# A change to a kernel

A Trainium2 kernel in raw Bass. Each change is traced through the code before it is run; then its result is given, and at the end why.

## The inputs

From the reference program:

~~~python
kernel_name = 'mk_gps_d1_gnn_r8_0c7856'
~~~

The reference program's inputs, by name, type and shape:

~~~text
x: float32 [1250, 1024]
src: int32 [40000]
dst: int32 [40000]
L0_gnn_W: float32 [1024, 1024]
L0_gnn_b: float32 [1024]
L0_mix_w_qkv: float32 [1024, 3072]
L0_mix_b_qkv: float32 [3072]
L0_mix_w_proj: float32 [1024, 1024]
L0_mix_b_proj: float32 [1024]
L0_ffn_w_gate: float32 [384, 1024]
L0_ffn_w_up: float32 [384, 1024]
L0_ffn_w_down: float32 [1024, 384]
~~~

## The kernel

This version passes the check below. Parts that the changes do not touch are left out, as marked.

~~~python
from contextlib import ExitStack
import concourse.bass as bass
from concourse import mybir
F32 = mybir.dt.float32
F32R = mybir.dt.float32r
F16 = mybir.dt.float16
BF16 = mybir.dt.bfloat16
I32 = mybir.dt.int32
ALU = mybir.AluOpType
ACT = mybir.ActivationFunctionType
AX = mybir.AxisListType
ds = bass.ds
# ... lines 13 to 16 left out
def gps_layer(nc, x, src, dst, w_gnn, b_gnn, w_qkv, b_qkv, w_proj, b_proj, w_gate, w_up, w_down, out):
    N, D = x.shape
    P = 125
    T = N // P
    KD = D // 128
    E = src.shape[0]
    Q = 4
    G = E // (P * Q)
    HC = 512
    NH, HD = 16, 64
    HK = HC // 2
    NPAIR = NH // 2
    I = w_up.shape[0]
    KI = I // 128
    CW = 418
    CS = (N - CW) // 2
    NC = 3
# ... lines 34 to 48 left out
    def pack(at, end, *tensors):
        made = []
        for name, shape, dt in tensors:
            made.append(place(name, shape, dt, at))
            at += size(shape, dt)
        assert at <= end, (tensors[0][0], at - end)
        return made
    RX = region(T * D * 4)
    R1 = region(T * D * 4)
    R2 = region(T * D * 4)
    RA = region(size([P, T, N], F32))
    RW = region(2 * KD * HC * 4)
    end = top[0]
# ... lines 62 to 73 stand in the diff
    (xTh, xTl, RK, L) = pack(R2, RW,
        ("xTh", [128, KD, N], F32R), ("xTl", [128, KD, N], F32R),
        ("RK", [128, 2, 2, HC], F32),
        ("L", [128, NPAIR // 2, 128], F32))
    (WAh, WAl) = pack(RW, end, ("WAh", [128, KD, HC], F32R), ("WAl", [128, KD, HC], F32R))
# ... lines 79 to 89 stand in the diff
        ("tmp", [P, 4, HK], F32))
    (Q0h, Q0l) = pack(RX, R1, ("Q0h", [128, NPAIR // 2, N], F32R), ("Q0l", [128, NPAIR // 2, N], F32R))
    (Q1h, Q1l) = pack(R1, R2, ("Q1h", [128, NPAIR // 2, N], F32R), ("Q1l", [128, NPAIR // 2, N], F32R))
    QS = [(Q0h, Q0l), (Q1h, Q1l)]
    (Q0u, Q0v) = pack(RX, R1, ("Q0u", [128, NPAIR // 2, N], F32), ("Q0v", [128, NPAIR // 2, N], F32))
    (Q1u, Q1v) = pack(R1, R2, ("Q1u", [128, NPAIR // 2, N], F32), ("Q1v", [128, NPAIR // 2, N], F32))
    QF = [(Q0u, Q0v), (Q1u, Q1v)]
    (MBh, MBl, xs, bp) = pack(R2, RA, ("MBh", [128, NPAIR, HC], F32R), ("MBl", [128, NPAIR, HC], F32R),
        ("xs", [P, 3, HC], F32), ("bp", [P, HC], F32))
    MS = [(place("MAh", [128, NPAIR, HC], F32R, RW), place("MAl", [128, NPAIR, HC], F32R, RW + KD * HC * 4)), (MBh, MBl)]
    Ar = place("Ar", [P, T, N], F32R, RA)
    X1 = place("X1", [P, T, D], F32, R2)
    HS = [pack(r, r + T * D * 4, (f"hs{n}h", [P, T, HC], F32R), (f"hs{n}l", [P, T, HC], F32R)) for n, r in enumerate((RX, R1))]
    hr = place("hr", [P, 8, HC], F32, RW)
    x2 = place("x2", [P, T, D], F32, RX)
# ... lines 105 to 111 left out
    ident = place("ident", [128, 128], F32)
    KVB = place("KVB", [128, NPAIR, 128], F32)
    mask = place("mask", [128, 128], F32)
    ones = place("ones", [128, 2], F32)
    b8 = place("b8", [KD, 128], F32, R2 + 16384)
    bq = place("bq", [128, KD], F32)
# ... lines 118 to 122 left out
    bnd = place("bnd", [1, 3 * T + 2], I32)
# ... lines 124 to 128 left out
    A_d = nc.dram_tensor("A_d", [N, N], F32, kind="Internal").ap()
    h_d = nc.dram_tensor("h_d", [N, D], F32, kind="Internal").ap()
    y_d = nc.dram_tensor("y_d", [N, D], F32, kind="Internal").ap()
    W_d = nc.dram_tensor("W_d", [3, 2, 128, 3 * D], F32, kind="Internal").ap()
    s1 = small[0:P, 0:T]; negm = small[0:P, T:2 * T]; s2 = small[0:P, 2 * T:3 * T]
    rstd = small[0:P, 3 * T:4 * T]; nmr = small[0:P, 4 * T:5 * T]
    deg = small[0:P, 5 * T:6 * T]; dis = small[0:P, 6 * T:7 * T]
    mhalf = small[0:P, 7 * T:8 * T]
    var2 = small[0:P, 8 * T:9 * T]; rstd2 = small[0:P, 9 * T:10 * T]
    nmr2 = small[0:P, 10 * T:11 * T]; m2 = small[0:P, 11 * T:12 * T]
    amax = small[:, 120:140]
    gmax = small[:, 140:150]
    sc = small[:, 150:170]
# ... lines 142 to 149 stand in the diff
        bank = [ctx.enter_context(nc.psum_tensor(f"bank{i}", [128, 512], F32)) for i in range(8)]
        def sem(name):
            return ctx.enter_context(nc.semaphore(name))
        s_consts = sem("consts")
        s_ld_e = sem("ld_e")
        s_ld_x = sem("ld_x")
        s_ld_bq = sem("ld_bq")
        s_ef = sem("ef")
        s_cmm_ready = sem("cmm_ready")
        s_e_tr = sem("e_tr")
        s_eT_ready = sem("eT_ready")
        s_rng_mm = sem("rng_mm")
# ... lines 162 to 168 stand in the diff
        s_self_loops = sem("self_loops")
        s_d_acc = sem("d_acc")
        s_a_st = sem("a_st")
        s_deg_mm = sem("deg_mm")
        s_deg_cp = sem("deg_cp")
        s_dmax = sem("dmax")
        s_dmax_all = sem("dmax_all")
        s_flag = sem("flag")
# ... lines 177 to 181 left out
        s_xn_ready = sem("xn_ready")
        s_tr_mm = sem("tr_mm")
        s_tr_hi = sem("tr_hi")
        s_tr_lo = sem("tr_lo")
# ... lines 186 to 191 left out
        s_f_st = sem("f_st")
# ... lines 193 to 202 left out
        s_sp_lo = sem("sp_lo")
        s_ld_bk = sem("ld_bk")
        s_kv_free = sem("kv_free")
        s_kv_mm = sem("kv_mm")
        s_kv_raw = sem("kv_raw")
        s_kv_er = sem("kv_er")
        s_kv_ready = sem("kv_ready")
        s_kvt_mm = sem("kvt_mm")
        s_kvt_a = sem("kvt_a")
        s_kvt_d = sem("kvt_d")
        s_q_mm = sem("q_mm")
        s_q_e = sem("q_e")
        s_q_r = sem("q_r")
# ... lines 216 to 223 left out
        s_m_mm = sem("m_mm")
# ... lines 225 to 237 left out
        s_ld_x1 = sem("ld_x1")
# ... lines 239 to 280 left out
        s_ld_k = [s_ld_k0, s_ld_k1]
# ... lines 282 to 285 left out
        def cols(h):
            return slice(HC * h, HC * (h + 1))
        def f32(t):
            return t.bitcast(F32)
        @block.sync
        def _(sp):
            wk = w_qkv.rearrange("(k p) n -> p k n", p=128)
            wp = w_proj.rearrange("(k p) n -> p k n", p=128)
            for i, e in enumerate((dst, src)):
                sp.dma_start(Ei[:, i, :], e.rearrange("(g p) -> g p", p=Q * P)).then_inc(s_ld_e, 16)
            sp.dma_start(b8[:], b_qkv[0:D].rearrange("(k p) -> k p", p=128)).then_inc(s_ld_bq, 16)
            sp.dma_start(X[:], x.rearrange("(t p) d -> p t d", p=P)).then_inc(s_ld_x, 16)
            sp.wait_ge(s_xn_ready, T)
            sp.dma_start(bg[:], b_gnn.partition_broadcast(P)).then_inc(s_ld_bg, 16)
            down = w_down.rearrange("(p a) i -> p (a i)", p=128)
            for n in range(GJ + FJ):
                f = n - GJ
                if f < 0:
                    to, rows = wr[:, n % 2, :], w_gnn[128 * n:128 * (n + 1), :]
                elif f < 3:
                    to, rows = fr[:, f % 2, :], down[:, D * f:D * (f + 1)]
# ... lines 307 to 312 stand in the diff
            sp.wait_ge(s_a_st, 16 * T)
            for n in range(32):
                c, kp = divmod(n, 4)
                if n >= 2 and n - 2 < 24:
                    sp.wait_ge(s_sp_lo, n - 1)
                elif n >= 2:
                    sp.wait_ge(s_m_mm, 2 * (n - 2 - 24 + 1))
                for half in range(2):
                    if c < 4:
                        w = wk[:, 2 * kp:2 * kp + 2, D * (1 + half) + HK * c:D * (1 + half) + HK * (c + 1)]
                    else:
                        c0 = HC * (c % 2) + HK * half
                        w = (wk if c < 6 else wp)[:, 2 * kp:2 * kp + 2, c0:c0 + HK]
                    sp.dma_start(RK[:, n % 2, :, HK * half:HK * (half + 1)], w).then_inc(s_ld_k[n % 2], 16)
                if n == 3:
                    sp.wait_ge(s_f_st, 32 * FJ)
                    sp.dma_start(bkv[:], b_qkv[D:3 * D].partition_broadcast(P)).then_inc(s_ld_bk, 16)
            xt = x.rearrange("(t p) d -> t p d", p=P)
            yt = y_d.rearrange("(t p) d -> t p d", p=P)
            ht = h_d.rearrange("(t p) d -> t p d", p=P)
            sp.wait_ge(s_q_mm, NQ)
            sp.dma_start(bp[:], b_proj[cols(0)].partition_broadcast(P)).then_inc(s_ld_bp, 16)
            for i in range(3):
                sp.dma_start(xs[:, i, :], xt[i][:, cols(0)]).then_inc(s_xs[i], 16)
            sp.wait_ge(s_m_mm, 2 * NPAIR)
            sp.dma_start(Ar[:].bitcast(F32), A_d.rearrange("(t p) n -> p t n", p=P)).then_inc(s_ld_a, 16)
            def gnn_features(n):
                if n >= 8:
                    sp.wait_ge(s_hs_lo, n - 7)
                sp.dma_start(hr[:, n % 8, :], ht[n % T][:, cols(n // T)]).then_inc(s_hr[n % 8], 16)
            for i in range(3, 2 * T):
                if i == T:
                    sp.wait_ge(s_p_ev, T)
                    sp.dma_start(bp[:], b_proj[cols(1)].partition_broadcast(P)).then_inc(s_ld_bp, 16)
                if i == T + 4:
                    sp.wait_ge(s_p_mm, T)
                    for n in range(4):
                        sp.wait_ge(s_hst[n], 16 * 5)
                    for n in range(8):
                        gnn_features(n)
                sp.wait_ge(s_ys[i % 3], 16 * (i // 3))
                sp.dma_start(xs[:, i % 3, :], xt[i % T][:, cols(i // T)]).then_inc(s_xs[i % 3], 16)
# ... lines 355 to 363 stand in the diff
            sp.wait_ge(s_xq_mm, 3 * KD)
            for part, t in enumerate((Wgh, Wgl)):
                sp.dma_start(f32(t[:].rearrange("p k n -> p (k n)")), W_d[1, part]).then_inc(s_ld_wg, 16)
            sp.wait_ge(s_u_mm, 2 * KI * NC)
            for part, t in enumerate((Wdh, Wdl)):
                sp.dma_start(f32(t[:].rearrange("p k n -> p (k n)")), W_d[0, part]).then_inc(s_ld_wd, 16)
            ot = out.rearrange("(t p) d -> t p d", p=P)
            for t in range(T):
                sp.wait_ge(s_dn_ev, 2 * (t + 1))
                sp.dma_start(ot[t], X1[:, t, :]).then_inc(s_stored, 16)
            sp.wait_ge(s_stored, 16 * T)
        @block.gpsimd
        def _(pool):
# ... lines 377 to 393 left out
            const(pool.affine_select(out=ident[:], in_=ident[:], compare_op=ALU.not_equal, fill=1.0, base=0, pattern=[[-1, 128]], channel_multiplier=1))
# ... lines 395 to 400 left out
            pool.wait_ge(s_consts, CONSTS)
            pool.wait_ge(s_sum2, T)
            pool.tensor_scalar(s2, s2, 1.0 / D, 1e-5, ALU.mult, ALU.add).then_inc(s_pchain, 1)
            pool.wait_ge(s_pchain, 1)
            pool.tensor_tensor(rstd, s2, mhalf, ALU.pow).then_inc(s_pchain, 1)
# ... lines 406 to 422 stand in the diff
            pool.partition_all_reduce(gmax[:, 8:9], gmax[:, 9:10], 128, bass.bass_isa.ReduceOp.max).then_inc(s_dmax_all, 1)
            ht = h_d.rearrange("(t p) d -> t p d", p=P)
            for i in range(2 * T):
                pool.wait_ge(s_h_b, i + 1)
                pool.dma_start(ht[i % T][:, cols(i // T)], hst[:, i % 4, :]).then_inc(s_hst[i % 4], 16)
                n = AFTER.get(i, 0)
                if n >= GJ:
                    f = n - GJ
                    pool.wait_ge(s_wt_hi, 2 * (n + 1))
                    pool.wait_ge(s_wt_lo, 2 * (n + 1))
                    for part, t in enumerate((FSh, FSl)):
                        if f < 3:
                            to = W_d[0, part][:, D * f:D * (f + 1)].rearrange("p (k n) -> p k n", n=128)
                        else:
                            w, a = divmod(f - 3, KI)
                            to = W_d[1 + w, part].rearrange("p (k n) -> p k n", n=I)[:, :, 128 * a:128 * (a + 1)]
                        pool.dma_start(to, f32(t[:])).then_inc(s_f_st, 16)
            def lows(i):
                half, c, m = i // (4 * NC), i // 4 % NC, i % 4
# ... lines 442 to 445 left out
            for i in range(NQ):
                half, c, m = i // (4 * NC), i // 4 % NC, i % 4
# ... lines 448 to 467 left out
        def _(act):
            act.wait_ge(s_ld_x, 16)
            act.wait_ge(s_consts, CONSTS)
            for t in range(T):
                act.activation(xn[:, t, :], X[:, t, :], ACT.Copy, accum_out=s1[:, t:t + 1]).then_inc(s_sum1, 1)
            act.wait_ge(s_sum1, T)
            act.activation(negm, s1, ACT.Copy, scale=-1.0 / D).then_inc(s_mean1, 1)
            act.wait_ge(s_mean1, 1)
            for t in range(T):
                act.activation(xn[:, t, :], X[:, t, :], ACT.Square, bias=negm[:, t:t + 1], accum_out=s2[:, t:t + 1]).then_inc(s_sum2, 1)
            act.wait_ge(s_rstd_ready, 1)
            for t in range(T):
                act.activation(xn[:, t, :], X[:, t, :], ACT.Identity, scale=rstd[:, t:t + 1], bias=nmr[:, t:t + 1]).then_inc(s_xn_ready, 1)
            for t in range(T):
                act.wait_ge(s_a_mm, t + 1)
# ... lines 483 to 495 stand in the diff
                    b = 4 * (u % 2)
                    ps = bank[4 + u % 4][:, :].rearrange("p (k n) -> p k n", n=128)
                    act.wait_ge(s_wt_mm, u + 1)
                    if n < GJ:
                        h, a = divmod(n, 4)
                        act.activation(WS[1 - h][0][:, b:b + 4, 128 * a:128 * (a + 1)], ps, ACT.Copy).then_inc(s_wt_hi, 1)
                    else:
                        if u % 2 == 0 and n > GJ:
                            act.wait_ge(s_f_st, 32 * (n - GJ))
                        act.activation(FSh[:, b:b + 4, :], ps, ACT.Copy).then_inc(s_wt_hi, 1)
            def split_high(n, to, waits):
                act.wait_ge(s_ld_k[n % 2], waits)
                act.activation(WS[to][0][:, 2 * (n % 4):2 * (n % 4) + 2, :], RK[:, n % 2, :, :], ACT.Copy).then_inc(s_sp_hi, 1)
# ... lines 509 to 517 left out
            with act.Fori(0, 2) as jj:
                for par in range(2):
                    j = jj * 2 + par
                    for t in range(T):
# ... lines 522 to 525 left out
                        if t % 2 == 1 and t < 8:
                            kp = t // 2
# ... lines 528 to 538 left out
            def finish_query(i):
                half, c, m = i // (4 * NC), i // 4 % NC, i % 4
# ... lines 541 to 544 left out
            def query_high(i):
                half, c, m = i // (4 * NC), i // 4 % NC, i % 4
# ... lines 547 to 550 left out
            for i in range(NQ):
                half, c, m = i // (4 * NC), i // 4 % NC, i % 4
# ... lines 553 to 590 left out
            for g in range(2):
                for i in range(KI):
                    for c in range(NC):
                        o = (CW - CS) * (c > 0)
                        act.wait_ge(s_u_mm, n + 1)
                        act.activation((up, gate)[g][:, i, CS * c + o:CS * c + CW], bank[n % 4][:, o:CW], ACT.Copy, scale=sc[:, 0:1]).then_inc(s_u_ev, 1)
# ... lines 597 to 600 left out
            for k in range(KI):
                act.activation(oh[:, k, :], gate[:, k, :], ACT.Copy, bias=-MAGIC).then_inc(s_o_hi, 1)
        @block.vector
        def _(dve):
            dve.wait_ge(s_ld_e, 16 * 2)
            dve.wait_ge(s_consts, CONSTS)
            for i in range(2):
                dve.tensor_copy(Ef[:, i, :], Ei[:, i, :]).then_inc(s_ef, 1)
            dve.wait_ge(s_ef, 2)
            dve.tensor_reduce(cmm[:, 0:1], Ef[:, 0, :], AX.X, ALU.min).then_inc(s_cmm_ready, 1)
            dve.tensor_reduce(cmm[:, 1:2], Ef[:, 0, :], AX.X, ALU.max).then_inc(s_cmm_ready, 1)
# ... lines 612 to 617 stand in the diff
            dve.scalar_tensor_tensor(out=ov[:], in0=bank[1][0:T, 0:G], scalar=tb[:, 0:1], in1=ovt[:], op0=ALU.is_ge, op1=ALU.mult).then_inc(s_rng_ready, 1)
            dve.wait_ge(s_rng_ready, 2)
            dve.tensor_tensor(rev[:], ov[:], rev[:], ALU.mult).then_inc(s_rng_ready, 1)
            dve.tensor_tensor(gp1[:], ov[:], gp1[:], ALU.mult).then_inc(s_rng_ready, 1)
            dve.wait_ge(s_rng_ready, 4)
            dve.tensor_reduce(tl[:, 0:1], rev[:], AX.X, ALU.max).then_inc(s_rng_ready, 1)
            dve.tensor_reduce(tl[:, 1:2], gp1[:], AX.X, ALU.max).then_inc(s_rng_ready, 1)
            dve.wait_ge(s_rng_ready, 6)
            dve.tensor_scalar(tl[:, 2:3], tl[:, 0:1], -1.0, float(G), ALU.mult, ALU.add).then_inc(s_rng_ready, 1)
            dve.wait_ge(s_rng_ready, 7)
            dve.tensor_scalar(tl[:, 3:4], tl[:, 2:3], float(G - 2), None, ALU.min).then_inc(s_rng_ready, 1)
            dve.wait_ge(s_rng_ready, 8)
            dve.tensor_scalar(tl[:, 4:5], tl[:, 3:4], 2.0, None, ALU.add).then_inc(s_rng_ready, 1)
# ... lines 631 to 637 left out
            dve.tensor_tensor(ov[0:1, 0:T], ovt[0:1, 0:T], ovt[0:1, T:2 * T], ALU.subtract).then_inc(s_rng_ready, 1)
            dve.tensor_copy(bnd[0:1, T:3 * T], ovt[0:1, T:3 * T]).then_inc(s_bnd_ready, 1)
            dve.wait_ge(s_rng_ready, 13)
            dve.tensor_scalar(bnd[0:1, 0:T], ov[0:1, 0:T], float(G), None, ALU.add).then_inc(s_bnd_ready, 1)
            dve.wait_ge(s_bnd_ready, 2)
            dve.sem_inc(s_oh_free, Q)
            dve.sem_inc(s_a_ev, 2)
            dve.sem_inc(s_kvt_a, 4)
            dve.sem_inc(s_kvt_d, 2)
            dve.wait_ge(s_eT_ready, 2)
            with dve.Fori(0, T) as t:
                first = dve.value_load(bnd[0:1, ds(t, 1)], min_val=0, max_val=2 * G)
                begin = dve.value_load(bnd[0:1, ds(t + T, 1)], min_val=0, max_val=G * T)
                last = dve.value_load(bnd[0:1, ds(t + 2 * T, 1)], min_val=2, max_val=G * T)
                with dve.Fori(begin, last) as step:
# ... lines 653 to 675 stand in the diff
                i.then_inc(s_fq, 1)
                dve.wait_ge(s_fq, cq[0])
            def quantise_weight(n):
                w = fr[:, n % 2, :]
                w3 = w.rearrange("p (b e) -> p b e", e=BLK)
                dve.wait_ge(s_ld_j[n % 2], 16 * (n // 2 + 1))
                link(dve.tensor_reduce(wmx[:, 0, :], w3, AX.X, ALU.max, apply_absolute_value=True))
                link(dve.tensor_scalar(wmx[:, 0, :], wmx[:, 0, :], 1.0 / WMAX, FLOOR, ALU.mult, ALU.max))
                link(dve.reciprocal(wmx[:, 1, :], wmx[:, 0, :]))
                link(dve.tensor_tensor(w3, w3, wmx[:, 1, :].unsqueeze(2).to_broadcast([128, NB, BLK]), ALU.mult))
                link(dve.tensor_scalar(w, w, MAGIC, MAGIC, ALU.add, ALU.subtract))
                link(dve.tensor_scalar(w, w, WMAX, -WMAX - 1.0, ALU.min, ALU.max))
                link(dve.tensor_tensor(w3, w3, wmx[:, 0, :].unsqueeze(2).to_broadcast([128, NB, BLK]), ALU.mult))
            def low(n):
                for u in (2 * n, 2 * n + 1):
# ... lines 691 to 693 left out
                    if n < GJ:
                        h, a = divmod(n, 4)
                        at = (slice(0, 128), slice(b, b + 4), slice(128 * a, 128 * (a + 1)))
                        dve.tensor_tensor(WS[1 - h][1][at], ps, f32(WS[1 - h][0][at]), ALU.subtract).then_inc(s_wt_lo, 1)
                    else:
                        if u % 2 == 0 and n > GJ:
                            dve.wait_ge(s_f_st, 32 * (n - GJ))
                        dve.tensor_tensor(FSl[:, b:b + 4, :], ps, f32(FSh[:, b:b + 4, :]), ALU.subtract).then_inc(s_wt_lo, 1)
            def split_low(n, to):
                at = (slice(0, 128), slice(2 * (n % 4), 2 * (n % 4) + 2), slice(0, HC))
                dve.wait_ge(s_sp_hi, n + 1)
                dve.tensor_tensor(WS[to][1][at], RK[:, n % 2, :, :], f32(WS[to][0][at]), ALU.subtract).then_inc(s_sp_lo, 1)
            dve.wait_ge(s_ld_bg, 16)
            for n in range(4):
                low(n)
            for i in range(2 * T):
                h = i // T
                dve.wait_ge(s_h_mm, i + 1)
# ... lines 712 to 717 stand in the diff
                    if GJ <= n + 1 < GJ + FJ:
                        quantise_weight(n + 1)
                if i in SPLIT0:
                    split_low(SPLIT0[i], 1)
            dve.wait_ge(s_ld_bk, 16)
            dve.wait_ge(s_h_b, 2 * T)
            dve.sem_inc(s_kv_free, 5)
            dve.sem_inc(s_kv_ready, 2)
            with dve.Fori(0, 2) as jj:
                for par in range(2):
                    j = jj * 2 + par
                    for t in range(T + 1):
                        if t < T:
                            dve.wait_ge(s_kv_mm, j * T + t + 1)
                            dve.tensor_tensor(KV[:, t, 0:HK], bank[t % 5][0:P, 0:HK], bkv[:, ds(j * HK, HK)], ALU.add)
                            dve.tensor_tensor(KV[:, t, HK:HC], bank[t % 5][0:P, HK:HC], bkv[:, ds(j * HK + D, HK)], ALU.add).then_inc(s_kv_raw, 1)
# ... lines 734 to 738 left out
                        if t % 2 == 1 and t < 8:
                            kp = t // 2
# ... lines 741 to 748 left out
            def invert(i):
                half, c, m = i // (4 * NC), i // 4 % NC, i % 4
# ... lines 751 to 756 left out
            for i in range(NQ):
                half, c, m = i // (4 * NC), i // 4 % NC, i % 4
# ... lines 759 to 773 left out
            for i in range(2 * NPAIR):
                h, p = divmod(i, NPAIR)
                dve.wait_ge(s_m_hi, i + 1)
                dve.tensor_tensor(MS[h][1][:, p, :], bank[i % 4][:, :], f32(MS[h][0][:, p, :]), ALU.subtract).then_inc(s_m_lo, 1)
            for i in range(2 * T):
# ... lines 779 to 781 left out
                dve.tensor_tensor(xs[:, i % 3, :], bank[4 + i % 4][0:P, :], xs[:, i % 3, :], ALU.add).then_inc(s_p_x, 1)
# ... lines 783 to 785 left out
                dve.tensor_tensor(xs[:, i % 3, :], xs[:, i % 3, :], bp[:], ALU.add).then_inc(s_p_ev, 1)
            def features_low(n):
                h, t = divmod(n, T)
                dve.wait_ge(s_hs_hi, n + 1)
                dve.scalar_tensor_tensor(out=HS[h][1][:, t, :], in0=hr[:, n % 8, :], scalar=dis[:, t:t + 1], in1=f32(HS[h][0][:, t, :]), op0=ALU.mult, op1=ALU.subtract).then_inc(s_hs_lo, 1)
# ... lines 791 to 799 stand in the diff
                dve.scalar_tensor_tensor(out=X1[:, t, cols(h)], in0=bank[i % 4][0:P, :], scalar=dis[:, t:t + 1], in1=X1[:, t, cols(h)], op0=ALU.mult, op1=ALU.add).then_inc(s_g_ev, 1)
                if h == 1:
                    dve.wait_ge(s_g_ev, T + t + 1)
                    if t >= 1:
                        dve.wait_ge(s_bn2, 2 * t)
                    for q in range(2):
                        dve.bn_stats(bst[:, q, :], X1[:, t, cols(q)]).then_inc(s_st2, 1)
# ... lines 807 to 810 left out
                    dve.tensor_scalar(var2[:, t:t + 1], bag[:, 1:2], 1e-5, None, ALU.add).then_inc(s_bn2, 1)
                    if t >= 1:
                        dve.wait_ge(s_x2_ready, t)
                        dve.tensor_reduce(amax[0:P, t - 1:t], x2[:, t - 1, :], AX.X, ALU.max, apply_absolute_value=True).then_inc(s_x2_max, 1)
# ... lines 815 to 873 left out
            dve.sem_inc(s_o_q, 1)
            for k in range(KI):
                dve.wait_ge(s_o_hi, k + 1)
                dve.scalar_tensor_tensor(out=ol[:, k, :], in0=gate[:, k, :], scalar=MAGIC, in1=f32(oh[:, k, :]), op0=ALU.subtract, op1=ALU.subtract).then_inc(s_o_lo, 1)
            for t in range(T):
                for h in range(2):
                    n = 2 * t + h
                    at = X1[:, t, :].rearrange("r (p a) -> r a p", a=KD)[:, 4 * h:4 * h + 4, :]
                    dve.wait_ge(s_dn_mm, n + 1)
                    dve.scalar_tensor_tensor(out=at, in0=bank[n % 4][0:P, :].rearrange("r (a p) -> r a p", a=4), scalar=sc[0:P, 8:9], in1=at, op0=ALU.mult, op1=ALU.add).then_inc(s_dn_ev, 1)
        @block.tensor
        def _(pe):
            pe.wait_ge(s_consts, CONSTS)
            pe.wait_ge(s_ef, 2)
# ... lines 888 to 894 stand in the diff
            m.then_inc(s_rng_mm, 1)
            pe.wait_ge(s_rng_ready, 11)
            pe.matmul(bank[2][0:1, 0:T], tl[:, 3:4], ident[0:T, 0:T], start=True, stop=True)
            pe.matmul(bank[2][0:1, T:2 * T], tl[:, 6:7], U[:], start=True, stop=True)
            pe.matmul(bank[2][0:1, 2 * T:3 * T], tl[:, 6:7], U[:], start=True, stop=False)
            pe.matmul(bank[2][0:1, 2 * T:3 * T], tl[:, 6:7], ident[0:T, 0:T], start=False, stop=True).then_inc(s_row_mm, 1)
            pe.wait_ge(s_bnd_ready, 2)
            with pe.Fori(0, T // 2) as tt:
                for par in range(2):
                    t = tt * 2 + par
                    begin = pe.value_load(bnd[0:1, ds(t + T, 1)], min_val=0, max_val=G * T)
                    last = pe.value_load(bnd[0:1, ds(t + 2 * T, 1)], min_val=2, max_val=G * T)
                    pe.wait_ge(s_a_ev, t + 1)
                    for b, (a, w) in enumerate(AW):
# ... lines 909 to 927 stand in the diff
                for k in range(count):
                    for left, right in terms:
# ... lines 930 to 947 stand in the diff
                    rows = wr[:, n % 2, :]
                else:
                    pe.wait_ge(s_fq, 7 * (n - GJ + 1))
                    rows = fr[:, n % 2, :]
                for u in (2 * n, 2 * n + 1):
                    if u >= 4:
                        pe.wait_ge(s_wt_lo, u - 3)
                    for q in range(4):
                        b = 4 * (u % 2) + q
                        m = pe.transpose(bank[4 + u % 4][:, 128 * q:128 * (q + 1)], rows[:, 128 * b:128 * (b + 1)], ident[:])
# ... lines 958 to 964 stand in the diff
                    pe.wait_ge(s_wt_lo, 8 * (h + 1))
                if i >= 4:
                    pe.wait_ge(s_h_b, i - 3)
                Wh, Wl = WS[1 - h]
                product(bank[i % 4][0:P, :], (
                    (lambda k: xTh[:, k, P * t:P * (t + 1)], lambda k: Wh[:, k, :]),
                    (lambda k: xTh[:, k, P * t:P * (t + 1)], lambda k: Wl[:, k, :]),
                    (lambda k: xTl[:, k, P * t:P * (t + 1)], lambda k: Wh[:, k, :])), KD).then_inc(s_h_mm, 1)
# ... lines 973 to 998 stand in the diff
            def denominators(i):
                half, c, m = i // (4 * NC), i // 4 % NC, i % 4
                o = (CW - CS) * (c > 0)
                pe.wait_ge(s_l_ready, 4 * (half + 1))
                pe.wait_ge(s_q_ready, i + 1)
# ... lines 1004 to 1022 stand in the diff
                h, p = divmod(i, NPAIR)
                n = 24 + i // 2
                if i % 2 == 0:
                    pe.wait_ge(s_ld_k[n % 2], 32 * (n // 2 + 1))
                if i >= 4:
                    pe.wait_ge(s_m_lo, i - 3)
                pe.matmul(bank[i % 4][:, :], KVB[:, p, :], RK[:, n % 2, p % 2, :], start=True, stop=True).then_inc(s_m_mm, 1)
            pe.wait_ge(s_q_lo, NQ)
            pe.wait_ge(s_m_lo, 2 * NPAIR)
            for i in range(2 * T):
                h, t = divmod(i, T)
# ... lines 1034 to 1071 left out
            for g in range(2):
                Wh, Wl = ((Wuh, Wul), (Wgh, Wgl))[g]
# ... lines 1074 to 1087 left out
            Wh, Wl = [w[:].rearrange("p k n -> p (k n)").rearrange("p (a b n) -> p a b n", b=KI, n=128) for w in (Wdh, Wdl)]
# ... lines 1089 to 1114 left out
~~~

## The check

Each version is built for the chip and then run in the instruction-level simulator with its race detector on. The run must end, and the outputs must be finite and agree with the reference within bounds. A version can fail by a data race, a semaphore race, a deadlock, NaN or inf, wrong values, a read of memory that it has not written, or a refusal by the build. The simulator fills memory that was never written with NaN and refuses most reads of bytes that still belong to an earlier tile.

## Change 1, to the kernel above

~~~diff
--- before.py
+++ after.py
@@ -62,12 +62,12 @@
     Q1 = R2 + 2 * KD * N * 4
     X = place("X", [P, T, D], F32, RX)
     xn = place("xn", [P, T, D], F32, R1)
-    (Dacc, Ei, Ef) = pack(R2, RA,
-        ("Dacc", [P, N], F32),
+    (Ei, Ef) = pack(R2, RA,
         ("Ei", [G, 2, Q * P], I32), ("Ef", [G, 2, Q * P], F32))
     Ac = place("Ac", [P, T, N], F32, RA)
-    (S1H, D1H, iota16, eT, gp1, rev, ov, ovt, zrow, zerob) = pack(RW, end,
+    (S1H, D1H, dif, iota16, eT, gp1, rev, ov, ovt, zrow, zerob) = pack(RW, end,
         ("S1H", [P, Q, N], BF16), ("D1H", [P, Q, 128], BF16),
+        ("dif", [P, Q, P], F16),
         ("iota16", [P, N], F16), ("eT", [P, G, 2, Q], F32),
         ("gp1", [T, G], F32), ("rev", [T, G], F32), ("ov", [T, G], F32), ("ovt", [T, G], F32),
         ("zrow", [P, 418], BF16), ("zerob", [P, 128], BF16))
@@ -79,11 +79,12 @@
     (WBh, WBl, hst) = pack(R1, R2, ("WBh", [128, KD, HC], F32R), ("WBl", [128, KD, HC], F32R),
         ("hst", [P, 4, HC], F32))
     WS = [(WAh, WAl), (WBh, WBl)]
-    (wr, bg, fr, FSh, FSl) = pack(RX, R1,
+    (wr, bg, fr, FSh, FSl, Dacc) = pack(RX, R1,
         ("wr", [128, 2, D], F32),
         ("bg", [P, D], F32),
         ("fr", [128, 2, D], F32),
-        ("FSh", [128, KD, 128], F32R), ("FSl", [128, KD, 128], F32R))
+        ("FSh", [128, KD, 128], F32R), ("FSl", [128, KD, 128], F32R),
+        ("Dacc", [P, N], F32))
     (KV, bkv, tmp) = pack(RX, R1,
         ("KV", [P, T, HC], F32),
         ("bkv", [P, 2 * D], F32),
@@ -142,8 +143,8 @@
     CONSTS = 18
     GJ = 8
     FJ = 9
-    AFTER = {i: 4 + i for i in range(GJ + FJ - 4)}
-    SPLIT0 = {GJ + FJ - 4 + i: i for i in range(4)}
+    AFTER = dict(zip((0, 2, 3, 5, 6, 8, 9, 11, 12, 13, 15, 16, 17), range(4, GJ + FJ)))
+    SPLIT0 = {10: 0, 14: 1, 18: 2, 19: 3}
     NQ = 2 * NC * 4
     ctx = ExitStack()
     with ctx:
@@ -162,7 +163,10 @@
         s_rng_ready = sem("rng_ready")
         s_row_mm = sem("row_mm")
         s_bnd_ready = sem("bnd_ready")
-        s_oh_ready = sem("oh_ready")
+        s_src_ready = sem("src_ready")
+        s_dst_ready = sem("dst_ready")
+        s_dif_ready = sem("dif_ready")
+        s_go = sem("go")
         s_oh_free = sem("oh_free")
         s_a_mm = sem("a_mm")
         s_a_ev = sem("a_ev")
@@ -307,6 +311,10 @@
                 else:
                     w, a = divmod(f - 3, KI)
                     to, rows = fr[:, f % 2, :], (w_gate, w_up)[w][128 * a:128 * (a + 1), :]
+                if n == 2:
+                    for t in range(T):
+                        sp.wait_ge(s_self_loops, t + 1)
+                        sp.dma_start(A_d[P * t:P * (t + 1), :], Ac[:, t, :]).then_inc(s_a_st, 16)
                 if n >= 2:
                     sp.wait_ge(s_wt_mm, 2 * (n - 1))
                 sp.dma_start(to, rows).then_inc(s_ld_j[n % 2], 16)
@@ -355,9 +363,13 @@
             for n in range(3):
                 sp.wait_ge(s_ys[n], 16 * ((2 * T + 2 - n) // 3))
             sp.wait_ge(s_p_mm, 2 * T)
-            sp.dma_start(X1[:], y_d.rearrange("(t p) d -> p t d", p=P)).then_inc(s_ld_x1, 16)
-            for n in range(8, 2 * T):
+            yp = y_d.rearrange("(t p) d -> p t d", p=P)
+            gnn_features(8)
+            gnn_features(9)
+            sp.dma_start(X1[:, :, cols(0)], yp[:, :, cols(0)]).then_inc(s_ld_x1, 16)
+            for n in range(10, 2 * T):
                 gnn_features(n)
+            sp.dma_start(X1[:, :, cols(1)], yp[:, :, cols(1)]).then_inc(s_ld_x1, 16)
             sp.wait_ge(s_hs_lo, 2 * T)
             for part, t in enumerate((Wuh, Wul)):
                 sp.dma_start(f32(t[:].rearrange("p k n -> p (k n)")), W_d[2, part]).then_inc(s_ld_wu, 16)
@@ -406,17 +418,36 @@
             pool.wait_ge(s_pchain, 2)
             pool.wait_ge(s_mean1, 1)
             pool.tensor_tensor(nmr, negm, rstd, ALU.mult).then_inc(s_rstd_ready, 1)
-            for t in range(T):
+            pool.wait_ge(s_xn_ready, T)
+            pool.memset(Dacc[:], 0.0).then_inc(s_d_acc, 1)
+            pool.wait_ge(s_bnd_ready, 2)
+            pool.wait_ge(s_eT_ready, 2)
+            pool.sem_inc(s_dst_ready, Q)
+            def targets(t):
+                first = pool.value_load(bnd[0:1, ds(t, 1)], min_val=0, max_val=2 * G)
+                begin = pool.value_load(bnd[0:1, ds(t + T, 1)], min_val=0, max_val=G * T)
+                last = pool.value_load(bnd[0:1, ds(t + 2 * T, 1)], min_val=2, max_val=G * T)
+                with pool.Fori(begin, last) as step:
+                    g = pool.snap(nc.s_assert_within(step + first - G, 0, G - 1, skip_runtime_bounds_check_because='the steps of a tile take groups from its first to its last'))
+                    pool.wait_ge(s_dst_ready, step * Q + Q)
+                    pool.tensor_tensor(dif[:], iota16[:, ds(t * P, P)].unsqueeze(1).to_broadcast([P, Q, P]), eT[:, ds(g, 1), 0, :].rearrange("p a q -> p (a q)").unsqueeze(2).to_broadcast([P, Q, P]), ALU.subtract).then_inc(s_dif_ready, 1)
+                    pool.wait_ge(s_dif_ready, step + 1)
+                    for q in range(Q):
+                        pool.wait_ge(s_oh_free, step * Q + q + 1)
+                        pool.sem_inc(s_go, 1)
+                        pool.tensor_scalar(D1H[:, q, 0:P], dif[:, q, :], 0.0, None, ALU.is_equal).then_inc(s_dst_ready, 1)
+            def accumulate(t):
                 pool.wait_ge(s_a_ev, t + 3)
-                own = Ac[:, t, P * t:P * (t + 1)]
+                own = Ac[:, ds(t, 1), ds(P * t, P)].rearrange("p a n -> p (a n)")
                 pool.tensor_tensor(own, own, ident[0:P, 0:P], ALU.add).then_inc(s_self_loops, 1)
                 pool.wait_ge(s_self_loops, t + 1)
-                pool.dma_start(A_d[P * t:P * (t + 1), :], Ac[:, t, :]).then_inc(s_a_st, 16)
-                if t == 0:
-                    pool.tensor_copy(Dacc[:], Ac[:, 0, :]).then_inc(s_d_acc, 1)
-                else:
-                    pool.wait_ge(s_d_acc, t)
-                    pool.tensor_tensor(Dacc[:], Dacc[:], Ac[:, t, :], ALU.add).then_inc(s_d_acc, 1)
+                pool.wait_ge(s_d_acc, t + 1)
+                pool.tensor_tensor(Dacc[:], Dacc[:], Ac[:, ds(t, 1), :].rearrange("p a n -> p (a n)"), ALU.add).then_inc(s_d_acc, 1)
+            targets(0)
+            with pool.Fori(1, T) as t:
+                targets(t)
+                accumulate(t - 1)
+            accumulate(T - 1)
             pool.wait_ge(s_deg_cp, 2)
             pool.tensor_tensor(dis, deg, mhalf, ALU.pow).then_inc(s_dis_ready, 1)
             pool.wait_ge(s_dmax, 1)
@@ -483,13 +514,12 @@
                 for b, (a, w) in enumerate(AW):
                     i = act.activation(Ac[:, t, a:a + w], bank[3 * (t % 2) + b][0:P, 0:w], ACT.Copy)
                 i.then_inc(s_a_ev, 1)
-            act.wait_ge(s_deg_mm, 1)
             n = 0
             for k in range(KD):
                 for a in range(0, T, 4):
                     w = P * min(4, T - a)
                     act.wait_ge(s_tr_mm, n + 1)
-                    act.activation(xTh[:, k, P * a:P * a + w], bank[n % 4][:, 0:w], ACT.Copy).then_inc(s_tr_hi, 1)
+                    act.activation(xTh[:, k, P * a:P * a + w], bank[(6 + n) % 8][:, 0:w], ACT.Copy).then_inc(s_tr_hi, 1)
                     n += 1
             def high(n):
                 for u in (2 * n, 2 * n + 1):
@@ -612,6 +642,7 @@
             dve.wait_ge(s_e_tr, 1)
             for i in range(2):
                 dve.tensor_copy(eT[:, :, i, :], bank[6 + i][0:P, 0:Q * G].rearrange("p (q g) -> p g q", q=Q)).then_inc(s_eT_ready, 1)
+            dve.tensor_copy(bq[:], bank[7][:, Q * G:Q * G + KD]).then_inc(s_deg_cp, 1)
             dve.wait_ge(s_rng_mm, 1)
             dve.tensor_scalar(ovt[:], bank[0][0:T, 0:G], tb[:, 1:2], None, ALU.is_le).then_inc(s_rng_ready, 1)
             dve.wait_ge(s_rng_ready, 1)
@@ -653,23 +684,19 @@
                     g = dve.snap(nc.s_assert_within(step + first - G, 0, G - 1, skip_runtime_bounds_check_because='the steps of a tile take groups from its first to its last'))
                     for q in range(Q):
                         dve.wait_ge(s_oh_free, step * Q + q + 1)
-                        dve.tensor_scalar(D1H[:, q, 0:P], iota16[:, ds(t * P, P)], eT[:, ds(g, 1), 0, q], None, ALU.is_equal)
-                        dve.tensor_scalar(S1H[:, q, :], iota16[:], eT[:, ds(g, 1), 1, q], None, ALU.is_equal).then_inc(s_oh_ready, 1)
-            dve.wait_ge(s_deg_mm, 1)
-            dve.tensor_copy(deg, bank[6][0:P, 0:T]).then_inc(s_deg_cp, 1)
-            dve.tensor_copy(bq[:], bank[7][:, 0:KD]).then_inc(s_deg_cp, 1)
-            dve.wait_ge(s_deg_cp, 2)
-            dve.tensor_reduce(gmax[0:P, 9:10], deg, AX.X, ALU.max).then_inc(s_dmax, 1)
+                        dve.tensor_scalar(S1H[:, q, :], iota16[:], eT[:, ds(g, 1), 1, q], None, ALU.is_equal).then_inc(s_src_ready, 1)
             dve.wait_ge(s_a_st, 16 * T)
             n = 0
             for k in range(KD):
                 for a in range(0, T, 4):
                     w = P * min(4, T - a)
                     dve.wait_ge(s_tr_hi, n + 1)
-                    dve.tensor_tensor(xTl[:, k, P * a:P * a + w], bank[n % 4][:, 0:w], f32(xTh[:, k, P * a:P * a + w]), ALU.subtract).then_inc(s_tr_lo, 1)
+                    dve.tensor_tensor(xTl[:, k, P * a:P * a + w], bank[(6 + n) % 8][:, 0:w], f32(xTh[:, k, P * a:P * a + w]), ALU.subtract).then_inc(s_tr_lo, 1)
                     n += 1
-            dve.wait_ge(s_dmax_all, 1)
-            dve.tensor_copy(bnd[0:1, 3 * T:3 * T + 1], gmax[0:1, 8:9]).then_inc(s_flag, 1)
+            dve.wait_ge(s_deg_mm, 1)
+            dve.tensor_copy(deg, bank[0][0:P, 0:T]).then_inc(s_deg_cp, 1)
+            dve.wait_ge(s_deg_cp, 2)
+            dve.tensor_reduce(gmax[0:P, 9:10], deg, AX.X, ALU.max).then_inc(s_dmax, 1)
             cq = [0]
             def link(i):
                 cq[0] += 1
@@ -712,6 +739,9 @@
                 if i >= 4:
                     dve.wait_ge(s_hst[i % 4], 16 * (i // 4))
                 dve.tensor_tensor(hst[:, i % 4, :], bank[i % 4][0:P, :], bg[:, cols(h)], ALU.add).then_inc(s_h_b, 1)
+                if i == 0:
+                    dve.wait_ge(s_dmax_all, 1)
+                    dve.tensor_copy(bnd[0:1, 3 * T:3 * T + 1], gmax[0:1, 8:9]).then_inc(s_flag, 1)
                 if i in AFTER:
                     n = AFTER[i]
                     low(n)
@@ -791,9 +821,10 @@
             dve.wait_ge(s_dis_ready, 1)
             for n in range(T):
                 features_low(n)
-            dve.wait_ge(s_ld_x1, 16)
             for i in range(2 * T):
                 h, t = divmod(i, T)
+                if t == 0:
+                    dve.wait_ge(s_ld_x1, 16 * (h + 1))
                 if h == 0:
                     features_low(T + t)
                 dve.wait_ge(s_g_mm, i + 1)
@@ -888,7 +919,8 @@
             for i in range(2):
                 for q in range(Q):
                     m = pe.transpose(bank[6 + i][0:P, G * q:G * (q + 1)], Ef[:, i, P * q:P * (q + 1)], ident[0:G, 0:G])
-            m.then_inc(s_e_tr, 1)
+            pe.wait_ge(s_ld_bq, 16)
+            pe.transpose(bank[7][:, Q * G:Q * G + KD], b8[:], ident[0:KD, 0:KD]).then_inc(s_e_tr, 1)
             pe.wait_ge(s_cmm_ready, 2)
             for i in range(2):
                 m = pe.matmul(bank[i][0:T, 0:G], cmm[:, i:i + 1].to_broadcast([G, T]), ident[0:G, 0:G], start=True, stop=True)
@@ -909,19 +941,14 @@
                         pe.matmul(bank[3 * par + b][0:P, 0:w], zerob[:, 0:P], zrow[:, 0:w], start=True, stop=False, skip_group_check=True)
                     with pe.Fori(begin, last) as step:
                         for q in range(Q):
-                            pe.wait_ge(s_oh_ready, step * Q + q + 1)
+                            pe.wait_ge(s_dst_ready, step * Q + q + Q + 1)
+                            pe.wait_ge(s_src_ready, step * Q + q + 1)
                             for b, (a, w) in enumerate(AW):
                                 m = pe.matmul(bank[3 * par + b][0:P, 0:w], D1H[:, q, 0:P], S1H[:, q, a:a + w], start=False, stop=False, skip_group_check=True)
                             m.then_inc(s_oh_free, 1)
                     for b, (a, w) in enumerate(AW):
                         m = pe.matmul(bank[3 * par + b][0:P, 0:2], zerob[:, 0:P], zrow[:, 0:2], start=False, stop=True, skip_group_check=True)
                     m.then_inc(s_a_mm, 1)
-            pe.wait_ge(s_d_acc, T)
-            pe.wait_ge(s_ld_bq, 16)
-            for t in range(T):
-                m = pe.matmul(bank[6][0:P, t:t + 1], Dacc[:, P * t:P * (t + 1)], ones[0:P, 0:1], start=True, stop=True)
-            m = pe.transpose(bank[7][:, 0:KD], b8[:], ident[0:KD, 0:KD])
-            m.then_inc(s_deg_mm, 1)
             def product(to, terms, count):
                 last = len(terms) * count - 1
                 n = 0
@@ -930,18 +957,23 @@
                         m = pe.matmul(to, left(k), right(k), start=(n == 0), stop=(n == last))
                         n += 1
                 return m
-            pe.wait_ge(s_a_ev, T + 2)
             pe.wait_ge(s_xn_ready, T)
             n = 0
             for k in range(KD):
                 for a in range(0, T, 4):
-                    if n >= 4:
-                        pe.wait_ge(s_tr_lo, n - 3)
+                    if n in (2, 5):
+                        pe.wait_ge(s_a_ev, T + 1 + n // 5)
+                    if n >= 8:
+                        pe.wait_ge(s_tr_lo, n - 7)
                     for t in range(a, min(a + 4, T)):
-                        m = pe.transpose(bank[n % 4][:, P * (t - a):P * (t - a + 1)], xn[:, t, 128 * k:128 * (k + 1)], ident[0:P, 0:P])
+                        m = pe.transpose(bank[(6 + n) % 8][:, P * (t - a):P * (t - a + 1)], xn[:, t, 128 * k:128 * (k + 1)], ident[0:P, 0:P])
                     m.then_inc(s_tr_mm, 1)
                     n += 1
-            pe.wait_ge(s_deg_cp, 2)
+            pe.wait_ge(s_tr_lo, n)
+            pe.wait_ge(s_d_acc, T + 1)
+            for t in range(T):
+                m = pe.matmul(bank[0][0:P, t:t + 1], Dacc[:, P * t:P * (t + 1)], ones[0:P, 0:1], start=True, stop=True)
+            m.then_inc(s_deg_mm, 1)
             def transposed_weights(n):
                 if n < GJ:
                     pe.wait_ge(s_ld_j[n % 2], 16 * (n // 2 + 1))
@@ -958,7 +990,7 @@
                     m.then_inc(s_wt_mm, 1)
             for n in range(4):
                 transposed_weights(n)
-            pe.wait_ge(s_tr_lo, 3 * KD)
+            pe.wait_ge(s_deg_cp, 2)
             for i in range(2 * T):
                 h, t = divmod(i, T)
                 if t == 0:
@@ -973,26 +1005,46 @@
                 if i in AFTER:
                     transposed_weights(AFTER[i])
             pe.wait_ge(s_wt_lo, 2 * (GJ + FJ))
-            with pe.Fori(0, 2) as jj:
-                for par in range(2):
-                    j = jj * 2 + par
-                    Wh, Wl = WS[1 - par]
+            def kv_tiles(j, tiles):
+                Wh, Wl = WS[1 - j % 2]
+                for t in tiles:
                     pe.wait_ge(s_sp_lo, j * 4 + 4)
+                    pe.wait_ge(s_kv_free, j * T + t + 1)
+                    product(bank[t % 5][0:P, :], (
+                        (lambda k: xTh[:, k, P * t:P * (t + 1)], lambda k: Wh[:, k, :]),
+                        (lambda k: xTh[:, k, P * t:P * (t + 1)], lambda k: Wl[:, k, :]),
+                        (lambda k: xTl[:, k, P * t:P * (t + 1)], lambda k: Wh[:, k, :])), KD).then_inc(s_kv_mm, 1)
+            def kv_products(j):
+                pe.wait_ge(s_kv_ready, (j + 1) * T + 2)
+                pe.wait_ge(s_kvt_a, j * 4 + 4)
+                pe.wait_ge(s_kvt_d, j * 2 + 2)
+                for pr in range(2):
                     for t in range(T):
-                        pe.wait_ge(s_kv_free, j * T + t + 1)
-                        product(bank[t % 5][0:P, :], (
-                            (lambda k: xTh[:, k, P * t:P * (t + 1)], lambda k: Wh[:, k, :]),
-                            (lambda k: xTh[:, k, P * t:P * (t + 1)], lambda k: Wl[:, k, :]),
-                            (lambda k: xTl[:, k, P * t:P * (t + 1)], lambda k: Wh[:, k, :])), KD).then_inc(s_kv_mm, 1)
-                    pe.wait_ge(s_kv_ready, (j + 1) * T + 2)
-                    pe.wait_ge(s_kvt_a, j * 4 + 4)
-                    pe.wait_ge(s_kvt_d, j * 2 + 2)
-                    for pr in range(2):
-                        for t in range(T):
-                            pe.matmul(bank[5 + pr][:, 0:128], KV[:, t, HK + 128 * pr:HK + 128 * (pr + 1)], KV[:, t, 128 * pr:128 * (pr + 1)], start=(t == 0), stop=(t == T - 1))
-                        for t in range(T):
-                            m = pe.matmul(bank[5 + pr][:, 128:129], KV[:, t, 128 * pr:128 * (pr + 1)], ones[0:P, 0:1], start=(t == 0), stop=(t == T - 1))
-                    m.then_inc(s_kvt_mm, 1)
+                        pe.matmul(bank[5 + pr][:, 0:128], KV[:, t, HK + 128 * pr:HK + 128 * (pr + 1)], KV[:, t, 128 * pr:128 * (pr + 1)], start=(t == 0), stop=(t == T - 1))
+                    for t in range(T):
+                        m = pe.matmul(bank[5 + pr][:, 128:129], KV[:, t, 128 * pr:128 * (pr + 1)], ones[0:P, 0:1], start=(t == 0), stop=(t == T - 1))
+                m.then_inc(s_kvt_mm, 1)
+            def query_tile(i):
+                half, c, m = i // (4 * NC), i // 4 % NC, i % 4
+                Wh, Wl = WS[1 - half]
+                if i % (4 * NC) == 0:
+                    pe.wait_ge(s_sp_lo, 20 + 4 * half)
+                if i >= 4:
+                    pe.wait_ge(s_q_r, i - 3)
+                product(bank[m][:, 0:CW], (
+                    (lambda k: Wh[:, k, 128 * m:128 * (m + 1)], lambda k: xTh[:, k, CS * c:CS * c + CW]),
+                    (lambda k: Wh[:, k, 128 * m:128 * (m + 1)], lambda k: xTl[:, k, CS * c:CS * c + CW]),
+                    (lambda k: Wl[:, k, 128 * m:128 * (m + 1)], lambda k: xTh[:, k, CS * c:CS * c + CW])), KD).then_inc(s_q_mm, 1)
+            kv_tiles(0, range(2))
+            for j in range(4):
+                kv_tiles(j, range(2, T))
+                if j < 3:
+                    kv_tiles(j + 1, range(2))
+                else:
+                    pe.wait_ge(s_kv_free, 4 * T + 2)
+                    query_tile(0)
+                    query_tile(1)
+                kv_products(j)
             pe.wait_ge(s_kvt_d, 10)
             pe.wait_ge(s_kvt_a, 20)
             pe.wait_ge(s_kv_free, 4 * T + 5)
@@ -1004,19 +1056,10 @@
                 if i >= 2:
                     pe.wait_ge(s_q_dp, i - 1)
                 pe.matmul(bank[4 + i % 2][:, o:CW], L[:, m, :], QF[half][0][:, m, CS * c + o:CS * c + CW], start=True, stop=True).then_inc(s_q_den, 1)
-            for i in range(NQ):
-                half, c, m = i // (4 * NC), i // 4 % NC, i % 4
-                Wh, Wl = WS[1 - half]
-                if i % (4 * NC) == 0:
-                    pe.wait_ge(s_sp_lo, 20 + 4 * half)
-                if i >= 4:
-                    pe.wait_ge(s_q_r, i - 3)
-                product(bank[m][:, 0:CW], (
-                    (lambda k: Wh[:, k, 128 * m:128 * (m + 1)], lambda k: xTh[:, k, CS * c:CS * c + CW]),
-                    (lambda k: Wh[:, k, 128 * m:128 * (m + 1)], lambda k: xTl[:, k, CS * c:CS * c + CW]),
-                    (lambda k: Wl[:, k, 128 * m:128 * (m + 1)], lambda k: xTh[:, k, CS * c:CS * c + CW])), KD).then_inc(s_q_mm, 1)
-                if i >= 1:
-                    denominators(i - 1)
+            for i in range(1, NQ):
+                if i >= 2:
+                    query_tile(i)
+                denominators(i - 1)
             denominators(NQ - 1)
             pe.wait_ge(s_q_r, NQ)
             for i in range(2 * NPAIR):
~~~

### Trace

1. Diff in order.
- `Dacc` leaves R2 for the end of the RX pack. `dif` [P, Q, P] F16 joins the RW pack.
- `AFTER` becomes keys 0,2,3,5,6,8,9,11,12,13,15,16,17 mapped to n = 4..16. `SPLIT0` becomes {10:0, 14:1, 18:2, 19:3}.
- `s_oh_ready` is replaced by `s_src_ready`, `s_dst_ready`, `s_dif_ready`, `s_go`.
- sync: A_d stores move here at n == 2; the X1 load is halved.
- gpsimd: `targets`/`accumulate`, with D1H built here.
- scalar/vector/tensor: transposes use bank (6+n)%8; the `s_deg_mm` wait goes; `bq` is copied early; degrees go to bank 0; the flag copy moves into i == 0.
- vector: X1 wait per half. tensor: b8 transposed early; k/v tiles and query tiles 0 and 1 reordered.

2. Sizes. `amax` starts at 120 = 12T, so T = 10 and N = 1250; 2T = 20, which also covers keys up to 19. RX is 10·1024·4 = 40960 bytes. The pack is 8192+4096+8192+4096+4096+5000 = 33672, so it fits. Dacc lies over X: `pool.wait_ge(s_xn_ready, T)` before the memset orders it after the last X read. `dif` takes 1000 bytes in a region of at least 32768, where the named tiles need about 15.6 KB plus 48 bytes per group.

3. One-hot handshake. At step 0 gpsimd waits `s_dst_ready` 4, given by its own `sem_inc(s_dst_ready, Q)`, writes dif, waits `s_dif_ready` 1, then waits `s_oh_free` q+1, met by the vector engine's initial 4. TensorE waits `s_dst_ready` 5 and `s_src_ready` 1 for q = 0. At step 1, q = 0, the `s_oh_free` wait is 5: the first matmul group of step 0 has freed slot 0. `s_go` has no printed waiter. dif holds integers of magnitude at most 1249, exact in F16, so the test against 0.0 is sound.

4. `targets(t)` before `accumulate(t - 1)`: could it stall? For t = 1, TensorE's tile 1 needs `s_a_ev` 2, given at the start; tile 0 is evacuated on `s_a_mm` 1. `accumulate(0)` then waits `s_a_ev` 3, which arrives. The last, `accumulate(9)`, waits 12 = 2+10. No cycle here.

5. xTl over Ac. xTl spans R2+40000 to R2+80000, which is RA−960 to RA+39040. The vector engine waits only `s_a_st` 160, no longer for degrees. Can gpsimd still be reading Ac? Store 9 needs `s_self_loops` 10, issued after `accumulate(8)` waited `s_d_acc` 9, so rows 0..7 have been added. Rows 8 and 9 start at RA+40000, above xTl. RK does reach them, but its load comes after `s_wt_mm` waits, and TensorE waits `s_d_acc` 11 before those transposes.

6. Banks. n = 0,1 use banks 6,7, whose reads by the vector engine precede its `s_bnd_ready`. n = 2 uses bank 0 and waits `s_a_ev` 11 (tile 8); n = 5 uses bank 3 and waits 12 (tile 9); n = 8 waits `s_tr_lo` 1. Degrees into bank 0 wait `s_tr_lo` 24. The first feature product into bank 0 waits `s_deg_cp` 2, after the degree copy. These close.

7. The flag copy at vector i = 0 waits `s_dmax_all`. gpsimd reaches that reduction from `s_deg_cp` 2 and `s_dmax`, both signalled earlier by the vector engine; no printed wait on `s_h_b` precedes it on gpsimd. No cycle.

8. The new schedule. `AFTER` is 0:4, 2:5, 3:6, 5:7, 6:8, 8:9, 9:10, 11:11, 12:12, 13:13, 15:14, 16:15, 17:16. Weight half 1 needs n = 4..7 by i = 10; they are done at i = 5. Does WB come free for the first split at i = 10? n = 10 is transposed after product 9 on TensorE, and matmuls complete in order by the Trainium skill's TensorE page, so a free WB is signalled.

9. Can the data for that first split be there? At i = 10 the vector engine runs `split_low(0, 1)`, which waits `s_sp_hi` 1. That comes from `split_high(0)`, which waits on `s_ld_k[0]`. The only printed increment of `s_ld_k` is the RK load in the sync loop `for n in range(32)`.
That loop stands after the weight loop `for n in range(GJ + FJ)` in sync's program. There, n = 16 waits `s_wt_mm` 2·15 = 30. `s_wt_mm` rises once per u, so 30 needs u = 0..29, that is `transposed_weights(14)`. Under the new table that runs on TensorE after product 15.

10. Can TensorE get to i = 15 while the vector engine stands at i = 10? There `s_h_b` is 11, and the lows done are n = 0..10, so `s_wt_lo` = 22.
- i = 11: transposes n = 11, u = 22, 23, wait `s_wt_lo` 19, 20, met. They also need `s_fq` 7·4 = 28: weight 11 is quantised at key 9 with n = 10, met.
- i = 12: n = 12 needs `s_fq` 35, that is `quantise_weight(12)`, called at vector i = 11. Not reached.
TensorE stops at i = 12. Even without that, n = 13 would need `s_wt_lo` 23, from `low(11)` at vector i = 11, and product 15 would need `s_h_b` 12.

11. The circle: vector at i = 10 waits for `s_sp_hi`; scalar waits for the RK load; sync waits for `s_wt_mm` (at n = 14 already 26, u = 25, which is n = 12); TensorE waits for `s_fq` 35; that is the vector engine's next trip. Under the former table n = 14 was transposed at i = 10 and the first split stood at 13, so it did not close. The scalar lines for the loop are left out, but no placement of `split_high(0)` there can give RK data earlier, as its own wait needs the load.

12. Remaining places. The k/v reorder is reached only later: `kv_tiles` keeps the `s_sp_lo` and `s_kv_free` waits, and query tiles 0 and 1 add `s_kv_free` 42 for banks 0 and 1. The X1 halves wait 16 and 32 on one semaphore; sync issues the second only after `gnn_features` waits. Neither comes before the stall.

13. Weighing: the cycle of step 11 is fixed by program order and counts, on every schedule, and no earlier race was found. The forecast is a stop in the feature loop, with vector, scalar, sync and tensor waiting on each other.

Verdict before the run: it deadlocks (chance of passing: 4 in 100).

### Result

The version deadlocked.

~~~text
DeadlockException: Deadlock detected!
simulate(): machine quiescent with 7 timeline(s) still parked — deadlock:
  Core 0: SP waits for PE, PE waits for DVE, DVE waits for ACT, ACT waits for SP.
  The program has branches, so an instruction said to be still to come may never run.
  Core 0: SP is stuck at I-190 (DMACopy, kernel.py:320): wt_mm (Sem139) is 24 and must be >= 26. PE I-3979 (Matmult, kernel.py:989) would add 1, but comes 4 instructions after I-3975, where PE is stuck; 9 more instructions would add to it.
  Core 0: PE is stuck at I-3975 (EventSemaphore, just before kernel.py:989): fq (Sem149) is 28 and must be >= 35. DVE I-2061 (TensorReduce, kernel.py:709) would add 1, but comes 6 instructions after I-2051, where DVE is stuck; 34 more instructions would add to it.
  Core 0: DVE is stuck at I-2051 (TensorTensor, kernel.py:732): sp_hi (Sem152) is 0 and must be >= 1. ACT I-1085 (Activation, kernel.py:538) would add 1, but ACT is stuck at it; 15 more instructions would add to it.
  Core 0: ACT is stuck at I-1085 (Activation, kernel.py:538): ld_k0 (Sem150) is 0 and must be >= 32. SP I-196 (DMACopy, kernel.py:334) would add 16, but comes 3 instructions after I-190, where SP is stuck; 31 more instructions would add to it.
  Core 0: PL is stuck at I-684 (DMACopy, kernel.py:458): h_b (Sem144) is 11 and must be >= 12. DVE I-2054 (TensorTensor, kernel.py:741) would add 1, but comes 2 instructions after I-2051, where DVE is stuck; 8 more instructions would add to it.
~~~

## Trying a fix

Steps 9 to 11 of the trace found this circle: `SPLIT0` key 10 holds DVE on `sp_hi` 0 of 1 and ACT on `ld_k0` 0 of 32, so SP's `wt_mm` stays at 24 of 26 and PE's `fq` at 28 of 35. PL's `h_b` 11 of 12 only follows.

~~~diff
--- before.py
+++ after.py
@@ -144,6 +144,6 @@
     GJ = 8
     FJ = 9
-    AFTER = dict(zip((0, 2, 3, 5, 6, 8, 9, 11, 12, 13, 15, 16, 17), range(4, GJ + FJ)))
-    SPLIT0 = {10: 0, 14: 1, 18: 2, 19: 3}
+    AFTER = dict(zip((0, 2, 3, 5, 6, 8, 9, 10, 11, 12, 13, 15, 16), range(4, GJ + FJ)))
+    SPLIT0 = {14: 0, 17: 1, 18: 2, 19: 3}
     NQ = 2 * NC * 4
     ctx = ExitStack()
~~~

TensorE now transposes n = 14 at i = 13, so `s_wt_mm` reaches 30 and both first RK loads can start before DVE needs split 0 at i = 14. Its `s_fq` and `s_wt_lo` waits are met by DVE's i = 12. Loads 2 and 3 need only splits 0 and 1. The two tables stay disjoint. The reordered k/v part has not run yet: KV may be overwritten before `kv_products` reads it, unless left-out waits on `s_kvt_mm` likely cover that. Chance of passing: 82 in 100.

The patched version passed the check.

The pass confirms that the circle is gone and that no hidden fault stops the check; the patched version was not run on a chip. It cures the fault by order of trips, with no added wait. It gives up the split at trip 10: the splits stand at 14, 17, 18 and 19, n = 11, 12, 13, 15 and 16 are transposed one trip earlier, and n = 14 two trips earlier. No run tested the k/v or X1 hunks alone, and the left-out waits on `s_kvt_mm` stay a guess.

## Why change 1 failed

The case is decided by the code's own rule: each program waits in order, so an RK load cannot pass a weight load in front of it whose wait is unmet.

The same sync order stood in the passing kernel. There `AFTER` transposed n = 14 at trip 10, giving the `s_wt_mm` 30 that n = 16 needs, and the first split came at 13.

A chip would hang too (not run); the Trainium skill's page on debugging hangs names unsatisfiable semaphore waits as a cause.

The trace in hindsight. The forecast was right, by the real cause. Steps 9 to 11 decided it, and they hold. The message settles the one left-out point of step 11, where scalar calls `split_high(0)`: it waits for `s_ld_k[0]` at 32. The first run stopped before the k/v and X1 hunks, so step 12's look at them was untested there. The patched version ran through both and passed, which agrees with step 12 but tests neither hunk alone.

To carry over. When a schedule table moves a consumer to an earlier trip, or the work that its load waits for to a later one, check where the load stands in the loading engine's program, and whether every wait ahead of it can be met while the consumer stands at its trip.
